# A change to a kernel

A Trainium2 kernel in raw Bass. Each change is traced through the code before it is run; then its result is given, and at the end why.

## The inputs

From the reference program:

~~~python
kernel_name = 'mk_seq_preln_d1_jaxref_r2_fae7c4'
~~~

The reference program's inputs, by name, type and shape:

~~~text
L0_attn_x: float32 [8, 2048, 512]
L0_attn_in_proj_w: float32 [512, 1536]
L0_attn_in_proj_b: float32 [1536]
L0_attn_short_w: float32 [512, 1, 3]
L0_attn_short_b: float32 [512]
L0_attn_fw1: float32 [1, 64]
L0_attn_fb1: float32 [64]
L0_attn_fw2: float32 [64, 128]
L0_attn_fb2: float32 [128]
L0_attn_fw3: float32 [128, 1024]
L0_attn_fb3: float32 [1024]
L0_attn_out_w: float32 [512, 512]
L0_attn_out_b: float32 [512]
L0_ffn_W: float32 [32, 512, 512]
L0_ffn_b: float32 [32, 512]
L0_ffn_ids: int32 [8]
L0_ffn_weights: float32 [8]
~~~

## The kernel

This version passes the check below. Parts that the changes do not touch are left out, as marked.

~~~python
from contextlib import ExitStack
import numpy as np
import concourse.bass as bass
from concourse import mybir
F32 = mybir.dt.float32
F32R = mybir.dt.float32r
I32 = mybir.dt.int32
ALU = mybir.AluOpType
ACT = mybir.ActivationFunctionType
P = 128
B = 8
L = 2048
C = 512
# ... lines 14 to 17 left out
T = 16
SLOTS = 64
ROWS = 2 * SLOTS
KG = 2
GROUPS = SLOTS // KG
GB = B + 1
# ... lines 24 to 26 left out
SUB = 4
# ... lines 28 to 30 left out
EARLY = 2
def stage_matrices():
# ... lines 33 to 62 left out
    half = N2 // 2
# ... lines 64 to 69 left out
    for k in range(1, half):
        fsp[0, :, 0, k], fsp[0, :, 1, k] = c[:, k], -s[:, k]
        isp[0, k, 0, :], isp[1, k, 0, :] = 2 * c[:, k], -2 * s[:, k]
    for k in range(half):
        b = 2 * np.pi * m * (k + 0.5) / N2
        fsp[1, :, 0, half + k], fsp[1, :, 1, half + k] = np.cos(b), -np.sin(b)
        isp[0, half + k, 1, :], isp[1, half + k, 1, :] = 2 * np.cos(b), -2 * np.sin(b)
# ... lines 77 to 108 left out
def by_tile(rows):
    return rows.rearrange("(n h t) c -> h n t c", h=2, t=T)
def pipelined(eng, outer, tiles, stages):
    fill = max(lag for _, lag in stages)
    def step(i, s, last):
        for stage, lag in stages:
            t = s - lag
            if t >= tiles and not last:
                stage(i + 1, t - tiles)
            elif 0 <= t < tiles:
                stage(i, t)
    for s in range(fill):
        step(0, s, False)
    def one_pass(i, last):
        for s in range(fill, tiles + fill):
            step(i, s, last)
    one_pass(0, False)
    with eng.Fori(1, outer - 1) as i:
        one_pass(i, False)
    one_pass(outer - 1, True)
def old(b, t, n):
    return not (isinstance(b, int) and b * T + t < n)
def hyena_adapter_kernel(nc, x, in_w, in_b, short_w, short_b, fw1, fb1, fw2, fb2, fw3, fb3,
                         out_w, out_b, w_ad, b_ad, ids, weights, consts, out):
    ctx = ExitStack()
    spec1 = nc.dram_tensor("spec1", [ROWS * N2, B, C], F32, kind="Internal").ap()
    spec_f = nc.dram_tensor("spec_f", [ROWS * N2, C], F32, kind="Internal").ap()
    spec3 = nc.dram_tensor("spec3", [ROWS * N2, B, C], F32, kind="Internal").ap()
    gate_d = nc.dram_tensor("gate_d", [B, Q, P, SUB * C], F32, kind="Internal").ap()
    first_v = nc.dram_tensor("first_v", [B, C], F32, kind="Internal").ap()
    edge_f = nc.dram_tensor("edge_f", [2, P, T * C], F32, kind="Internal").ap()
    ad_mix = nc.dram_tensor("ad_mix", [P, CT, C], F32, kind="Internal").ap()
    ad_bias = nc.dram_tensor("ad_bias", [P, C], F32, kind="Internal").ap()
    def sem(name):
        return ctx.enter_context(nc.semaphore(name))
    def mm3(pe, out_ps, w_hi, w_lo, d_hi, d_lo, first, last):
        pe.matmul(out_ps, w_hi, d_hi, start=first, stop=False)
        pe.matmul(out_ps, w_hi, d_lo, start=False, stop=False)
        return pe.matmul(out_ps, w_lo, d_hi, start=False, stop=last)
    def prep(fc, mc):
        with ExitStack() as st:
# ... lines 150 to 155 left out
            GR = 5
# ... lines 157 to 161 left out
            late, wide_out = mc["xin"], mc["wide"].rearrange("p s b c -> p (s b) c")
# ... lines 163 to 202 left out
            w_high = sem("p_w_high")
# ... lines 204 to 223 left out
            s1_stored, e0_stored, e1_stored = mc["s1_stored"], mc["e0_stored"], mc["e1_stored"]
# ... lines 225 to 228 left out
            def edge_rows(q, t):
                return edge_f[q][:, t * C:(t + 1) * C]
            @block.sync
            def _(sp):
# ... lines 233 to 240 left out
                for h in range(2):
                    sp.dma_start(fc["xg0"][h * N1:(h + 1) * N1], by_tile(x[0])[h, :, 0:SUB, :]).then_inc(fc["x_in"][0], 16)
# ... lines 243 to 250 left out
                for t in range(T):
# ... lines 252 to 256 left out
                    sp.dma_start(spec_f.rearrange("(r h t) c -> t r h c", h=2, t=T)[t], s1o[:, t % 2]).then_inc(s1_stored[t % 2], 16)
                    if t in W_LOAD_AT:
                        kt = 2 + W_LOAD_AT.index(t)
# ... lines 260 to 263 left out
            def _(pool):
# ... lines 265 to 277 left out
                pool.tensor_tensor(m, fc["mv"][:, 0, :, 0], fc["minus"], ALU.mult).then_inc(fc["pow_step"], 1)
# ... lines 279 to 281 left out
                pool.tensor_tensor(m, m, r, ALU.mult).then_inc(fc["norm_ready"], 1)
                def s1_lows(k):
                    part = slice(k * (T // 4), (k + 1) * (T // 4))
                    pool.wait_ge(s1_high, k + 1)
                    pool.tensor_tensor(fc["s1l"][:, part], s1[:, part], fc["s1h"][:, part].bitcast(F32), ALU.subtract).then_inc(s1_low, 1)
                def w_lows(kt):
                    rows = wraw[:, kt % 2].rearrange("p (c w) -> p c w", w=3)
                    pool.wait_ge(w_high, 2 * kt + 2)
                    pool.tensor_tensor(fc["wvl"][:, kt], rows[:, :, 0], fc["wvh"][:, kt].bitcast(F32), ALU.subtract).then_inc(w_low, 1)
                    pool.tensor_tensor(fc["wgl"][:, kt], rows[:, :, 2], fc["wgh"][:, kt].bitcast(F32), ALU.subtract).then_inc(w_low, 1)
# ... lines 292 to 298 left out
            def _(act):
                act.wait_ge(net_in, 16 * 5)
                for q in range(TQ):
                    cols = slice(q * C, (q + 1) * C)
                    act.activation(h1[:, cols], pos[:, cols], ACT.Gelu, bias=b1c[:], scale=w1c[:]).then_inc(h1_done, 1)
                act.wait_ge(zeroed, 5)
                act.activation(inside_r[:], inside[:], ACT.Copy).then_inc(masks, 1)
                for q in range(TQ):
                    act.wait_ge(h2_ps, q + 1)
                    act.activation(h2[:, 1 + q * C:1 + (q + 1) * C], pA[q % 2][:], ACT.Gelu, bias=b2c[:]).then_inc(h2_done, 1)
                    if q == 1:
                        act.wait_ge(sliced, 2)
                        act.activation(b3hl[:], b3s[:], ACT.Copy).then_inc(bias_high, 1)
                        act.wait_ge(sliced, 3)
                        act.activation(b3ehl[:], b3e[:], ACT.Copy).then_inc(bias_high, 1)
                act.wait_ge(rows_in, 32)
                act.activation(ramp_r[:], ramp, ACT.Copy).then_inc(masks, 1)
# ... lines 316 to 319 left out
                def e1_copy(t):
# ... lines 321 to 323 left out
                    act.activation(e1[:, t % 3], pE[t % 2][:], ACT.Copy).then_inc(e1_done, 1)
                def s1_copy(t):
# ... lines 326 to 328 left out
                    act.activation(s1o[:, t % 2], pS[t % 2][:], ACT.Copy).then_inc(s1_out, 1)
                for e in range(T + LAG):
# ... lines 331 to 334 left out
                    if e in W_AT:
                        kt = W_AT.index(e)
                        rows = wraw[:, kt % 2].rearrange("p (c w) -> p c w", w=3)
                        act.wait_ge(w_in[kt % 2], 16 * (kt // 2 + 1))
                        act.activation(fc["wvh"][:, kt], rows[:, :, 0], ACT.Copy).then_inc(w_high, 1)
                        act.activation(fc["wgh"][:, kt], rows[:, :, 2], ACT.Copy).then_inc(w_high, 1)
                    if e == min(S1_AT):
                        act.wait_ge(mats_in, 64)
                    if e in S1_AT:
                        k = S1_AT.index(e)
                        part = slice(k * (T // 4), (k + 1) * (T // 4))
                        act.activation(fc["s1h"][:, part], s1[:, part], ACT.Copy).then_inc(s1_high, 1)
                    if e == BIAS_AT:
                        act.wait_ge(mats_in, 64)
                        bias = bv3[:].rearrange("p (c w) -> p w c", w=3)
                        act.activation(fc["bvr"][:], bias[:, 0], ACT.Copy)
                        act.activation(fc["bgr"][:], bias[:, 2], ACT.Copy)
            @block.tensor
            def _(pe):
# ... lines 354 to 390 left out
                def stage1(t):
# ... lines 392 to 397 left out
                    for h in range(2):
                        half = slice(h * N1, (h + 1) * N1)
                        end = not (edge_row and h == 1)
                        mm = pe.matmul(pS[t % 2][:, h, :], s1[half, t, :], g[half, t % GR, :], start=True, stop=end)
                    if edge_row:
                        pe.wait_ge(before_done, 1)
                        mm = pe.matmul(pS[t % 2][:, 1, :], s1x[:], g_before[:], start=False, stop=True)
                    mm.then_inc(s1_ps, 1)
# ... lines 406 to 419 left out
            def _(dve):
# ... lines 421 to 425 left out
                dve.tensor_tensor(b3e[:], b3s[:], sbr[0:2 * BR], ALU.mult).then_inc(sliced, 1)
                dve.tensor_tensor(w3e[:], w3s[:], sbr[:], ALU.mult).then_inc(sliced, 1)
                dve.wait_ge(fc["x_in"][0], 32)
# ... lines 429 to 433 left out
                low = slice(BR, 2 * BR)
# ... lines 435 to 444 left out
                for e in range(T + 2):
                    rows = pA[e % 2]
                    dve.wait_ge(H_ps, e + 1)
                    if e < T:
                        if e >= GR:
                            dve.wait_ge(s1_ps, e - GR + 1)
                        dve.tensor_tensor(g[:, e % GR], rows[:], tap[:, 0], ALU.mult).then_inc(tap0, 1)
                    if 1 <= e <= T:
                        if e >= 3:
                            dve.wait_ge(tap01, e - 2)
                        dve.tensor_tensor(gx[:, e % 2], rows[:], tap[:, 1], ALU.mult).then_inc(tap1, 1)
                    if e == 1:
                        dve.tensor_tensor(g_before[:], rows[0:1, :], tap[0:1, 2, :], ALU.mult).then_inc(before_done, 1)
                    if e >= 2:
# ... lines 459 to 462 left out
                        dve.tensor_tensor(gy[:, t % 4], rows[:], tap[:, 2], ALU.mult).then_inc(tap2, 1)
# ... lines 464 to 473 left out
    def front(fc, mc):
        with ExitStack() as st:
# ... lines 476 to 482 left out
            xg, x_in = (fc["xg0"], sb("xg1", [P, SUB, C])), fc["x_in"]
# ... lines 484 to 489 left out
            s1o = mc["wide"].rearrange("p s (h t) c -> p s h t c", h=2)
# ... lines 491 to 503 left out
            ad_in = sem("f_ad_in")
# ... lines 505 to 507 left out
            passed = sem("f_passed")
# ... lines 509 to 522 left out
            s_stored, g_stored = mc["s_stored"], mc["g_stored"]
# ... lines 524 to 531 left out
            def in_prep(b, t):
                return isinstance(b, int) and b * T + t < 2
            @block.sync
            def _(sp):
                sp.dma_start(wgt[:], weights.rearrange("(a n) -> a n", a=1).partition_broadcast(P)).then_inc(ids_in, 16)
                sp.dma_start(idst[:], ids.rearrange("(a n) -> a n", a=1)).then_inc(ids_in, 16)
                def load_adapter(b, t):
                    if t != 1:
                        return
                    if isinstance(b, int) and b == 0:
                        sp.wait_ge(ids_in, 32)
                    which = sp.value_load(idst[0:1, b:b + 1] if isinstance(b, int) else idst[0:1, bass.ds(b, 1)],
# ... lines 544 to 546 left out
                    sp.dma_start(ad_load[:], w_ad[bass.ds(which, 1)].rearrange("a (t p) d -> (a p) t d", p=P)).then_inc(ad_in, 16)
                    sp.dma_start(adb_load[:], b_ad[bass.ds(which, 1)].partition_broadcast(P)).then_inc(ad_in, 16)
                def load_x(b, t):
                    if t % SUB or (isinstance(b, int) and b == 0 and t == 0):
                        return
                    slot = (t // SUB) % 2
                    sp.wait_ge(x_free, group_no(b, t) + 1)
                    for h in range(2):
                        sp.dma_start(xg[slot][h * N1:(h + 1) * N1], by_tile(x[b])[h, :, t:t + SUB, :]).then_inc(x_in[slot], 16)
# ... lines 556 to 559 left out
                def store(b, t):
                    if t % SUB != SUB - 1:
                        return
                    slot = (t // SUB) % 2
                    sp.wait_ge(s_out, tile_no(b, t) + 1)
                    rows = spec1.rearrange("(r h t) b c -> b h r t c", h=2, t=T)[b]
                    for h in range(2):
                        sp.dma_start(rows[h, :, t - SUB + 1:t + 1, :], s1o[:, slot, h]).then_inc(s_stored[slot], 16)
                def store_gate(b, t):
                    if t % SUB != SUB - 1:
                        return
                    slot = (t // SUB) % 2
                    sp.wait_ge(g_out, tile_no(b, t) + 1)
                    sp.sem_inc(passed_sp, 1)
                    sp.dma_start(gate_d[b, t // SUB], gto[:, slot].rearrange("p t c -> p (t c)")).then_inc(g_stored[slot], 16)
                def load_first_groups(b, t):
                    if not (isinstance(b, int) and b == B - 1 and t in (2, 5)):
                        return
                    g = (2, 5).index(t)
                    if g == 0:
                        for slot in range(2):
                            sp.wait_ge(s_stored[slot], 32 * (B - 1) * Q // 2)
                            sp.wait_ge(mc["s1_stored"][slot], 16 * T // 2)
                        for i in range(4):
                            sp.wait_ge(mc["e0_stored"][i], 16 * T // 4)
                        for i in range(3):
# ... lines 586 to 592 stand in the diff
                        sp.wait_ge(ad_used, MIX * B)
                        sp.dma_start(ad_mix, ad_sum[:]).then_inc(ad_stored, 16)
                        sp.dma_start(ad_bias, adb_sum[:]).then_inc(ad_stored, 16)
                pipelined(sp, B, T, [(load_x, 0), (save_v0, 5), (load_adapter, 6), (store_gate, 8), (store, 9), (store_mix, 11), (load_first_groups, 11)])
                sp.wait_ge(ad_stored, 32)
                sp.wait_ge(v0_out, 16 * B)
            @block.scalar
            def _(act):
                def norm(b, t):
                    if in_prep(b, t):
                        return
                    slot = (t // SUB) % 2
# ... lines 605 to 607 left out
                    op = act.activation(xn[:, t % 2], xg[slot][:, t % SUB], ACT.Identity,
                                        bias=shift[:, slot, t % SUB:t % SUB + 1],
                                        scale=rstd[:, slot, t % SUB:t % SUB + 1])
                    op.then_inc(xn_done, 1)
                def nt_high(b, t):
# ... lines 613 to 615 left out
                    act.activation(nth[:, t % 2], psT[t % 2][:].rearrange("p (k r) -> p k r", k=CT), ACT.Copy).then_inc(nt_hi, 1)
                def v_high(b, t):
# ... lines 618 to 620 left out
                    act.activation(vh[:, t % 2], v[:, t % 2], ACT.Copy).then_inc(v_hi, 1)
                def s_copy(b, t):
                    slot = (t // SUB) % 2
                    act.wait_ge(s_ps, tile_no(b, t) + 1)
                    if t % SUB == 0 and old(b, t, 2 * SUB):
                        act.wait_ge(s_stored[slot], 32 * (b * (Q // 2) + t // (2 * SUB)))
                    act.activation(s1o[:, slot, :, t % SUB], psS[t % 2][:], ACT.Copy).then_inc(s_out, 1)
# ... lines 628 to 631 left out
                pipelined(act, B, T, [(s_pair, 5), (nt_high, 3), (v_high, 4), (norm, 1)])
            @block.gpsimd
            def _(pool):
                pool.memset(ad_sum[:], 0.0).then_inc(ad_clear, 1)
                pool.memset(adb_sum[:], 0.0).then_inc(ad_clear, 1)
                def scalars(b, t):
                    if t % SUB or in_prep(b, t):
                        return
                    slot = (t // SUB) % 2
# ... lines 641 to 644 left out
                    pool.tensor_tensor(rstd[:, slot], mv[:, slot, :, 1], eps, ALU.add).then_inc(pow_step, 1)
                    pool.tensor_tensor(shift[:, slot], mv[:, slot, :, 0], minus, ALU.mult).then_inc(pow_step, 1)
                    pool.wait_ge(pow_step, 3 * n + 2)
                    pool.tensor_tensor(rstd[:, slot], rstd[:, slot], power, ALU.pow).then_inc(pow_step, 1)
                    pool.wait_ge(pow_step, 3 * n + 3)
                    pool.tensor_tensor(shift[:, slot], shift[:, slot], rstd[:, slot], ALU.mult).then_inc(norm_ready, 1)
# ... lines 651 to 653 left out
                pipelined(pool, B, T, [(scalars, 0), (v_low, 4)])
            @block.tensor
            def _(pe):
                def turn(b, t):
# ... lines 658 to 660 left out
                    for kt in range(CT):
                        mm = pe.transpose(psT[t % 2][:, kt * P:(kt + 1) * P], xn[:, t % 2, kt * P:(kt + 1) * P], ident[:])
                    mm.then_inc(t_ps, 1)
                def project_v(b, t):
# ... lines 665 to 667 left out
                    for kt in range(CT):
                        mm = mm3(pe, psV[:], nth[:, t % 2, kt], ntl[:, t % 2, kt], wvh[:, kt], wvl[:, kt],
                                 kt == 0, kt == CT - 1)
                    mm.then_inc(v_ps, 1)
                def project_g(b, t):
                    if old(b, t, 1):
                        pe.wait_ge(g_out, tile_no(b, t))
                    for kt in range(CT):
                        mm = mm3(pe, psG[:], nth[:, t % 2, kt], ntl[:, t % 2, kt], wgh[:, kt], wgl[:, kt],
                                 kt == 0, kt == CT - 1)
                    mm.then_inc(g_ps, 1)
                def stage1(b, t):
# ... lines 680 to 682 left out
                    lo, hi = slice(0, N1), slice(N1, P)
                    for half, h in ((lo, 0), (hi, 1)):
                        pe.matmul(psS[t % 2][:, h, :], s1h[half, t, :], vh[half, t % 2, :], start=True, stop=False)
                    for half, h in ((lo, 0), (hi, 1)):
                        pe.matmul(psS[t % 2][:, h, :], s1h[half, t, :], vl[half, t % 2, :], start=False, stop=False)
                    for half, h in ((lo, 0), (hi, 1)):
                        mm = pe.matmul(psS[t % 2][:, h, :], s1l[half, t, :], vh[half, t % 2, :], start=False, stop=True)
                    mm.then_inc(s_ps, 1)
# ... lines 691 to 698 left out
                pipelined(pe, B, T, [(stage1_pair, 5), (turn_pair, 2), (project_v, 4), (project_g, 4)])
            @block.vector
            def _(dve):
                dve.sem_inc(x_free, 2)
                def moments(b, t):
                    if t % SUB or in_prep(b, t):
                        return
                    slot = (t // SUB) % 2
                    n = group_no(b, t)
                    dve.wait_ge(x_in[slot], 32 * (b * (Q // 2) + t // (2 * SUB) + 1))
                    for i in range(SUB):
                        dve.bn_stats(stats[:, slot, i], xg[slot][:, i]).then_inc(bn_step, 1)
# ... lines 711 to 713 left out
                    dve.sem_inc(passed, 1)
                    for i in range(SUB):
                        dve.bn_aggr(mv[:, slot, i], stats[:, slot, i]).then_inc(mv_done, 1)
                def nt_low(b, t):
# ... lines 718 to 720 left out
                    if t % SUB == SUB - 1:
                        dve.sem_inc(x_free, 1)
# ... lines 723 to 729 left out
                def g_bias(b, t):
                    slot = (t // SUB) % 2
                    dve.wait_ge(g_ps, tile_no(b, t) + 1)
                    if t % SUB == 0 and old(b, t, 2 * SUB):
                        dve.wait_ge(g_stored[slot], 16 * (b * (Q // 2) + t // (2 * SUB)))
                    dve.tensor_tensor(gto[:, slot, t % SUB], psG[:], bgr[:], ALU.add).then_inc(g_out, 1)
                def mix(b, t):
                    if t >= MIX:
                        return
                    dve.wait_ge(ad_in, 32 * (b + 1))
# ... lines 740 to 742 left out
                    if isinstance(b, int) and b == 0:
                        dve.wait_ge(ids_in, 32)
                    w = wgt[:, b:b + 1] if isinstance(b, int) else wgt[:, bass.ds(b, 1)]
                    src, dst = (adb_load[:], adb_sum[:]) if t == CT else (ad_load[:, t], ad_sum[:, t])
                    dve.scalar_tensor_tensor(dst, src, w, dst, ALU.mult, ALU.add).then_inc(ad_used, 1)
                pipelined(dve, B, T, [(nt_low, 3), (v_bias, 4), (moments, 0), (g_bias, 4), (mix, 9)])
    def middle(bc, mc):
        with ExitStack() as st:
# ... lines 751 to 754 left out
            RA = 2
            RM = 4
            R2 = 2 * N2
            PAIRS = B // 2
            mats, xin, wo = mc["mats"], mc["xin"], mc["wide"]
            spec = sb("m_spec", [P, 2, 2, KG, C])
            m = sb("m_m", [P, RM, 2, KG, C])
            psA = [ps(f"m_psA{i}", [P, KG, C]) for i in range(RA)]
            psW = [ps(f"m_psW{i}", [P, 2, C]) for i in range(2)]
            wraw = bc["res"]
            passed = sem("m_passed")
# ... lines 766 to 772 stand in the diff
            f_done = sem("m_f_done")
            m_done = sem("m_m_done")
            w_ps = sem("m_w_ps")
            w_out = sem("m_w_out")
# ... lines 777 to 782 stand in the diff
            half = (slice(0, R2), slice(R2, P))
# ... lines 784 to 790 stand in the diff
                if isinstance(g, int):
                    return spec_dram[g * P:(g + 1) * P]
                return spec_dram[bass.ds(g * P, P)]
            @block.sync
            def _(sp):
                for slot in range(2):
                    sp.wait_ge(mc["s_stored"][slot], 32 * B * Q // 2)
                for g in range(2):
                    sp.dma_start(xin[:, g, B - 1], rows_of(spec1, g)[:, B - 1]).then_inc(last_in[g], 16)
                for slot in range(2):
                    sp.wait_ge(mc["g_stored"][slot], 16 * B * Q // 2)
# ... lines 802 to 820 stand in the diff
                for t in range(EARLY):
                    sp.dma_start(bc["gin"][:, t], gate_d[0, t // SUB].rearrange("p (s c) -> s p c", s=SUB)[t % SUB]).then_inc(bc["g_in"][t], 16)
                    for h in range(2):
                        sp.dma_start(bc["xin"][h * N1:(h + 1) * N1, t], by_tile(x[0])[h, :, t]).then_inc(bc["x_in"][t], 16)
                sp.wait_ge(low, 1)
                sp.dma_start(wraw[:], ad_mix).then_inc(bc["ad_in"], 16)
                for par in range(2):
                    sp.wait_ge(stored[0][par], 16 * GROUPS // 2)
                for t in range(EARLY):
                    sp.dma_start(bc["fin"][:, t], spec3.rearrange("(r h t) b c -> b t r h c", h=2, t=T)[0, t]).then_inc(bc["f_in"][t], 16)
            @block.gpsimd
            def _(pool):
                pool.wait_ge(high, 1)
                pool.tensor_tensor(bc["wol"][:], wraw[:], bc["woh"][:].bitcast(F32), ALU.subtract).then_inc(low, 1)
# ... lines 835 to 871 stand in the diff
                        pe.wait_ge(w_out, n - 1)
                    for part in range(2):
                        pe.wait_ge(m_done, 2 * n + part + 1)
                        pe.sem_inc(passed, 1)
                        whole = (back_w, swap_w)[part]
                        ws = ((back_first, swap_first)[part] if first else whole, whole)
                        for slot in range(KG):
                            for q in range(2):
                                mm = pe.matmul(psW[pair % 2][half[slot], q, :], ws[slot][half[q]],
# ... lines 881 to 905 stand in the diff
                        act.wait_ge(mc["s_stored"][par], 32 * B * Q // 2)
                    if pair % 2 == 0 and not at_first(i, s, 2):
                        act.wait_ge(stored[pair // 2][par], 16 * i)
                    act.activation(wo[:, par, 2 * pair:2 * pair + 2, :], psW[pair % 2][:], ACT.Copy).then_inc(w_out, 1)
                    if pair % 2:
# ... lines 911 to 941 stand in the diff
            def sb(name, shape, dt=F32):
                return st.enter_context(nc.sbuf_tensor(name, shape, dt))
            def ps(name):
                return st.enter_context(nc.psum_tensor(name, [P, C], F32))
            s4, woh, wol, wfh, wfl, v0_first, bor, bfr, ident = (
                bc[k] for k in ("s4", "woh", "wol", "wfh", "wfl", "v0_first", "bor", "bfr", "ident"))
            edge_a, fin, gin, xin, res = (bc[k] for k in ("edge_a", "fin", "gin", "xin", "res"))
            corr = sb("b_corr", [P, 2, C])
            o = sb("b_o", [P, 2, C])
# ... lines 951 to 957 left out
            v0 = sb("b_v0", [P, B, C])
            edge_b = sb("b_edge_b", [P, T - EARLY, 2, C])
# ... lines 960 to 971 left out
            edge_in, v0_in, f_in, g_in, x_in = (bc[k] for k in ("edge_in", "v0_in", "f_in", "g_in", "x_in"))
# ... lines 973 to 976 left out
            passed = sem("b_passed")
# ... lines 978 to 1004 left out
            def early(b, t):
                return isinstance(b, int) and b == 0 and t < EARLY
            def edge(q, t):
                return edge_a[:, t, q] if t < EARLY else edge_b[:, t - EARLY, q]
            TURN_AT = (1, 3)
            def turned_at(b, t):
                if isinstance(b, int) and b == 0 and t in TURN_AT:
                    return range(2 * TURN_AT.index(t), 2 * TURN_AT.index(t) + 2)
                return ()
# ... lines 1014 to 1026 stand in the diff
                        sp.dma_start(v0[:, k], first_v[k].rearrange("(a c) -> a c", a=1).partition_broadcast(P)).then_inc(v0_in, 16)
                def load_conv(b, t):
                    if early(b, t):
                        return
                    if old(b, t, 2):
                        sp.wait_ge(c_ps, no(b, t) - 1)
                    sp.dma_start(fin[:, t % 2], spec3.rearrange("(r h t) b c -> b t r h c", h=2, t=T)[b, t]).then_inc(f_in[t % 2], 16)
                def load_gate(b, t):
                    if early(b, t):
                        return
# ... lines 1037 to 1039 left out
                def load_x(b, t):
# ... lines 1041 to 1044 left out
                    for h in range(2):
                        sp.dma_start(xin[h * N1:(h + 1) * N1, t % D], by_tile(x[b])[h, :, t]).then_inc(x_in[t % D], 16)
                pipelined(sp, B, T, [(load_conv, 0), (load_edges, 0), (load_gate, 0), (load_x, 0), (load_v0, 0)])
            @block.gpsimd
            def _(pool):
# ... lines 1050 to 1053 left out
                pool.wait_ge(bc["rows_in"], 32)
                def scalars(b, t):
                    pool.wait_ge(mv_done, no(b, t) + 1)
                    if old(b, t, 2):
                        pool.wait_ge(z_done, no(b, t) - 1)
                    r, m = rstd[:, t % 2:t % 2 + 1], shift[:, t % 2:t % 2 + 1]
                    pool.tensor_tensor(r, mv[:, 1:2], eps[:], ALU.add).then_inc(pow_step, 1)
                    pool.tensor_tensor(m, mv[:, 0:1], minus[:], ALU.mult).then_inc(pow_step, 1)
                    pool.wait_ge(pow_step, 3 * no(b, t) + 2)
                    pool.tensor_tensor(r, r, power[:], ALU.pow).then_inc(pow_step, 1)
                    pool.wait_ge(pow_step, 3 * no(b, t) + 3)
                    pool.tensor_tensor(m, m, r, ALU.mult).then_inc(norm_ready, 1)
                def correct(b, t):
# ... lines 1067 to 1073 stand in the diff
                    v0b = v0_first[:] if at_start else v0[:, b] if isinstance(b, int) else v0[:, bass.ds(b, 1)].rearrange("p a c -> p (a c)")
                    pool.tensor_tensor(corr[:, t % 2], edge(0, t), v0b, ALU.mult).then_inc(corr_step, 1)
                    pool.wait_ge(corr_step, no(b, t) + 1)
                    pool.tensor_tensor(corr[:, t % 2], edge(1, t), corr[:, t % 2], ALU.subtract).then_inc(corr_done, 1)
                def bias_y(b, t):
                    pool.wait_ge(y_done, no(b, t) + 1)
                    if old(b, t, D):
                        pool.wait_ge(res_done, no(b, t) - D + 1)
                    pool.tensor_tensor(yb[:, t % D], y[:, t % 2], bfr[:], ALU.add).then_inc(yb_done, 1)
                pipelined(pool, B, T, [(correct, 0), (scalars, 3), (bias_y, 3)])
            @block.scalar
            def _(act):
                def o_high(b, t):
# ... lines 1087 to 1089 left out
                    act.activation(oh[:, t % 2], psP[:], ACT.Copy).then_inc(o_hi, 1)
# ... lines 1091 to 1096 left out
                def z_high(b, t):
# ... lines 1098 to 1100 left out
                    act.activation(zh[:, t % 2], psT[:], ACT.Copy).then_inc(z_hi, 1)
# ... lines 1102 to 1105 left out
                def w_high(b, t):
                    for d in turned_at(b, t):
                        act.wait_ge(wf_ps, d + 1)
                        act.activation(wfh[:, d], psF[d % 2][:], ACT.Copy).then_inc(wf_hi, 1)
                pipelined(act, B, T, [(z_high, 4), (o_high, 1), (norm, 3), (w_high, 0), (store, 6)])
                for i in range(D):
                    act.wait_ge(out_stored[i], 32 * B * T // D)
            @block.tensor
            def _(pe):
                pe.wait_ge(bc["s4_in"], 16)
                pe.wait_ge(bc["ident_in"], 16)
                def turn_w(b, t):
                    for d in turned_at(b, t):
                        if d == 0:
                            pe.wait_ge(bc["ad_in"], 16)
                        if d >= 2:
                            pe.wait_ge(wf_lo, d - 1)
                        for ot in range(CT):
                            mm = pe.transpose(psF[d % 2][:, ot * P:(ot + 1) * P], res[:, ot, d * P:(d + 1) * P], ident[:])
                        mm.then_inc(wf_ps, 1)
                def conv(b, t):
# ... lines 1127 to 1129 left out
                    for h in range(2):
                        mm = pe.matmul(psC[t % 2][h * N1:(h + 1) * N1, :], s4[:, h * T + t, :], fin[:, t % 2, h, :], start=True, stop=True)
                    mm.then_inc(c_ps, 1)
# ... lines 1133 to 1136 left out
                def turn_o(b, t):
# ... lines 1138 to 1140 left out
                    for ct in range(CT):
                        mm = pe.transpose(psP[:, ct * P:(ct + 1) * P], o[:, t % 2, ct * P:(ct + 1) * P], ident[:])
                    mm.then_inc(p_ps, 1)
                def project(b, t):
# ... lines 1145 to 1147 left out
                    for ct in range(CT):
                        mm = mm3(pe, psO[t % 2][:], oh[:, t % 2, ct * P:(ct + 1) * P], ol[:, t % 2, ct * P:(ct + 1) * P],
                                 woh[:, ct], wol[:, ct], ct == 0, ct == CT - 1)
                    mm.then_inc(o_ps, 1)
                def turn_z(b, t):
# ... lines 1153 to 1155 left out
                    for ct in range(CT):
                        mm = pe.transpose(psT[:, ct * P:(ct + 1) * P], z[:, t % 2, ct * P:(ct + 1) * P], ident[:])
                    mm.then_inc(t_ps, 1)
                def adapt(b, t):
                    pe.wait_ge(z_lo, no(b, t) + 1)
                    if isinstance(b, int) and b * T + t == 0:
# ... lines 1162 to 1164 left out
                    for ct in range(CT):
                        mm = mm3(pe, psF[t % 2][:], zh[:, t % 2, ct * P:(ct + 1) * P], zl[:, t % 2, ct * P:(ct + 1) * P],
                                 wfh[:, ct], wfl[:, ct], ct == 0, ct == CT - 1)
                    mm.then_inc(ff_ps, 1)
                pipelined(pe, B, T, [(conv_pair, 0), (turn_w, 0), (adapt, 5), (turn_z, 4), (turn_o, 1), (project, 2)])
            @block.vector
            def _(dve):
                dve.wait_ge(bc["rows_in"], 32)
# ... lines 1173 to 1176 left out
                def bias_x(b, t):
                    dve.wait_ge(x_in[t % D], 32 * (b * (T // D) + t // D + 1))
                    dve.tensor_tensor(xin[:, t % D], xin[:, t % D], bor[:], ALU.add).then_inc(xb_done, 1)
                def gate(b, t):
# ... lines 1181 to 1187 left out
                    dve.tensor_tensor(o[:, t % 2], corr[:, t % 2], gin[:, t % 2], ALU.mult).then_inc(o_done, 1)
# ... lines 1189 to 1191 left out
                def residual(b, t):
# ... lines 1193 to 1197 left out
                    dve.tensor_tensor(y[:, t % 2], psO[t % 2][:], xin[:, t % D], ALU.add).then_inc(y_done, 1)
# ... lines 1199 to 1203 left out
                    dve.sem_inc(passed, 1)
# ... lines 1205 to 1214 left out
                pipelined(dve, B, T, [(gate, 1), (residual, 3), (z_low, 4), (o_low, 1), (finish, 5), (bias_x, 0), (w_low, 0)])
    with ExitStack() as st:
        def hold(name, shape, dt=F32):
            return st.enter_context(nc.sbuf_tensor(name, shape, dt))
        fc = {
# ... lines 1220 to 1223 left out
            "xg0": hold("xg0", [P, SUB, C]), "x_in": [sem(f"f_x_in{i}") for i in range(2)], "xn": hold("xn", [P, 2, C]),
# ... lines 1225 to 1230 left out
        for name in ("power_set", "bn_step", "mv_done", "pow_step", "norm_ready", "xn_done"):
            fc[name] = sem("f_" + name)
        both = ExitStack()
        def hold_right(name, shape, dt=F32):
            return both.enter_context(nc.sbuf_tensor(name, shape, dt, side="right"))
        hold_right("right_pad", [P, 8])
        mc = {
            "xin": hold_right("m_xin", [P, 2, GB, C]), "mats": hold_right("mats", [P, 20 * N2]),
            "wide": hold_right("wide_out", [P, 2, B, C]),
            "s_stored": [sem(f"f_s_stored{i}") for i in range(2)], "g_stored": [sem(f"f_g_stored{i}") for i in range(2)],
# ... lines 1241 to 1246 stand in the diff
    with ExitStack() as st:
        def hold(name, shape, dt=F32):
            return st.enter_context(nc.sbuf_tensor(name, shape, dt))
        bc = {
            "s4": hold("b_s4", [P, N2, N1]),
            "woh": hold("woh", [P, CT, C], F32R), "wol": hold("wol", [P, CT, C], F32R),
            "wfh": hold("wfh", [P, CT, C], F32R), "wfl": hold("wfl", [P, CT, C], F32R),
            "v0_first": hold("b_v0_first", [P, C]), "bor": hold("bor", [P, C]), "bfr": hold("bfr", [P, C]),
            "ident": hold("b_ident", [P, P]),
            "fin": hold("b_fin", [P, 2, 2, C]), "gin": hold("b_gin", [P, 2, C]), "xin": hold("b_xin", [P, D, C]),
# ... lines 1257 to 1263 stand in the diff
        middle(bc, mc)
        both.close()
        back(bc)
_INS = ['L0_attn_x', 'L0_attn_in_proj_w', 'L0_attn_in_proj_b', 'L0_attn_short_w', 'L0_attn_short_b', 'L0_attn_fw1',
        'L0_attn_fb1', 'L0_attn_fw2', 'L0_attn_fb2', 'L0_attn_fw3', 'L0_attn_fb3', 'L0_attn_out_w', 'L0_attn_out_b',
        'L0_ffn_W', 'L0_ffn_b', 'L0_ffn_ids', 'L0_ffn_weights']
def kernel(**inputs):
    import concourse.bacc as _bacc
    from concourse.bass_utils import run_bass_kernel_spmd as _run
    nc = _bacc.Bacc("TRN2", target_bir_lowering=False, num_devices=1)
# ... lines 1274 to 1282 left out
    out = nc.dram_tensor("out_0_dram", (B, L, C), F32, kind="ExternalOutput").ap()
# ... lines 1284 to 1286 left out
~~~

## The check

Each version is built for the chip and then run in the instruction-level simulator with its race detector on. The run must end, and the outputs must be finite and agree with the reference within bounds. A version can fail by a data race, a semaphore race, a deadlock, NaN or inf, wrong values, a read of memory that it has not written, or a refusal by the build. The simulator fills memory that was never written with NaN and refuses most reads of bytes that still belong to an earlier tile. The race detector takes semaphore waits and drains, with what follows from them, as order. Queue order serves between TensorE's matmuls and transposes, except in the row-tile case below; on another engine it does not order a compute instruction's write after an earlier compute instruction's read, whatever the distance. It also counts as data races, when nothing orders them, two engines on one PSUM bank and 32-partition quadrant, reads included; two matmuls from different row tiles of one tiling mode into one bank and quadrant; and two Pool instructions in which different Q7 cores both read or both write the same 16 partitions, the cores being counted from each operand's start partition. A wait on an engine's compute instruction covers its earlier compute instructions. Most reads of SBUF or PSUM bytes last written under another tensor's name are refused, padding included.

## Change 1, to the kernel above

~~~diff
--- before.py
+++ after.py
@@ -586,7 +586,7 @@
                             sp.wait_ge(mc["e1_stored"][i], 16 * len(range(i, T, 3)))
                         sp.dma_start(mc["mats"][:], consts["mid"]).then_inc(mc["mats_in"], 16)
                     rows = slice(g * P, (g + 1) * P)
-                    sp.dma_start(mc["xin"][:, g, B], spec_f[rows]).then_inc(mc["early_in"][g], 16)
+                    sp.dma_start(mc["xin"][:, g, B], spec_f[rows]).then_inc(mc["filter_in"][g], 16)
                     sp.dma_start(mc["xin"][:, g, 0:B - 1], spec1[rows, 0:B - 1]).then_inc(mc["early_in"][g], 16)
                 def store_mix(b, t):
                     if isinstance(b, int) and b == B - 1 and t == MIX:
@@ -766,7 +766,7 @@
             w_in = sem("m_w_in")
             high = sem("m_high")
             low = sem("m_low")
-            x_in = [sem(f"m_x_in{i}") for i in range(2)]
+            x_in = [[sem(f"m_x_in{k}{i}") for i in range(2)] for k in range(2)]
             last_in = [sem(f"m_last_in{i}") for i in range(2)]
             a_ps = sem("m_a_ps")
             f_ps = sem("m_f_ps")
@@ -777,6 +777,8 @@
             stored = bc["spec_stored"]
             block = st.enter_context(nc.Block())
             GS = 2 + PAIRS
+            PAIR_AT = (0, 1, 3, 5)
+            FILTER_AT = (2, 4)
             S = 2 * GS
             (data_first, data_w, same_first, same_w, cross_first, cross_w, back_first, back_w,
              swap_first, swap_w) = (mats[:, k * R2:(k + 1) * R2] for k in range(10))
@@ -784,7 +786,7 @@
             def group(i, s):
                 return i * 2 + s // GS
             def pair_no(i, s):
-                return group(i, s) * PAIRS + s % GS - 2
+                return group(i, s) * PAIRS + PAIR_AT.index(s % GS)
             def at_first(i, s, groups=1):
                 return isinstance(i, int) and i == 0 and s // GS < groups
             def rows_of(spec_dram, g):
@@ -802,19 +804,21 @@
                 def load(i, s):
                     if s % GS or at_first(i, s, 2):
                         return
-                    par = s // GS
-                    sp.wait_ge(a_ps, (group(i, s) - 1) * PAIRS)
-                    sp.dma_start(xin[:, par, B], rows_of(spec_f, group(i, s))).then_inc(x_in[par], 16)
-                    sp.dma_start(xin[:, par, 0:B], rows_of(spec1, group(i, s))).then_inc(x_in[par], 16)
+                    par, g = s // GS, group(i, s)
+                    sp.wait_ge(f_ps, 2 * g - 2)
+                    sp.dma_start(xin[:, par, B], rows_of(spec_f, g)).then_inc(mc["filter_in"][par], 16)
+                    for k in range(2):
+                        batches = slice(k * B // 2, (k + 1) * B // 2)
+                        sp.wait_ge(a_ps, 4 * g - 6 + 2 * k)
+                        sp.dma_start(xin[:, par, batches], rows_of(spec1, g)[:, batches]).then_inc(x_in[k][par], 16)
                 def load_w(i, s):
                     if isinstance(i, int) and i > 0 and s == 0:
                         sp.dma_start(wraw[:], out_w.rearrange("(k p) c -> p k c", p=P)).then_inc(w_in, 16)
                 pipelined(sp, GROUPS // 2, S, [(load, 0), (load_w, 0)])
                 sp.dma_start(bc["s4"][:], consts["s4"]).then_inc(bc["s4_in"], 16)
                 sp.dma_start(bc["v0_first"][:], first_v[0].rearrange("(a c) -> a c", a=1).partition_broadcast(P)).then_inc(bc["v0_in"], 16)
-                for t in range(EARLY):
-                    for q in range(2):
-                        sp.dma_start(bc["edge_a"][:, t, q], edge_f[q][:, t * C:(t + 1) * C]).then_inc(bc["edge_in"][t], 16)
+                for q in range(2):
+                    sp.dma_start(bc["edge_a"][:, :, q], edge_f[q][:, 0:EARLY * C].rearrange("p (t c) -> p t c", t=EARLY)).then_inc(bc["edge_in"][0], 16)
                 sp.dma_start(bc["bor"][:], out_b.rearrange("(a c) -> a c", a=1).partition_broadcast(P)).then_inc(bc["rows_in"], 16)
                 sp.dma_start(bc["bfr"][:], ad_bias).then_inc(bc["rows_in"], 16)
                 sp.dma_start(bc["ident"][:], consts["ident"]).then_inc(bc["ident_in"], 16)
@@ -835,37 +839,59 @@
             @block.tensor
             def _(pe):
                 pe.wait_ge(mc["mats_in"], 16)
-                def forward(i, s):
-                    par, k = s // GS, s % GS
-                    first = at_first(i, s)
-                    g = group(i, s)
-                    if k == 0:
-                        if at_first(i, s, 2):
-                            pe.wait_ge(mc["early_in"][par], 32)
-                        else:
-                            pe.wait_ge(x_in[par], 32 * i)
-                        if not first:
-                            pe.wait_ge(m_done, 2 * (g * PAIRS - 1))
-                    elif k == 1:
-                        if not first:
-                            pe.wait_ge(m_done, 2 * g * PAIRS)
-                    else:
-                        if k == GS - 1 and at_first(i, s, 2):
-                            pe.wait_ge(last_in[par], 16)
-                        if k < 4:
-                            pe.wait_ge(f_done, 2 * g + k - 1)
-                        else:
-                            pe.wait_ge(m_done, 2 * (pair_no(i, s) - 1))
-                    w = ((same_first if first else same_w) if k == 0 else (cross_first if first else cross_w) if k == 1
-                         else data_first if first else data_w)
+                def pair_products(g, par, pair, w, ps_a):
                     pe.sem_inc(passed, 1)
                     for q in range(2):
                         for slot in range(KG):
-                            mm = pe.matmul(psA[k % RA][half[q], slot, :], w[half[slot]],
-                                           xin[half[slot], par, B if k < 2 else 2 * (k - 2) + q, :], start=True, stop=True)
-                    mm.then_inc(f_ps if k < 2 else a_ps, 1)
+                            mm = pe.matmul(ps_a[half[q], slot, :], w[half[slot]], xin[half[slot], par, 2 * pair + q, :],
+                                           start=True, stop=True)
+                    mm.then_inc(a_ps, 1)
+                def filter_products(par, w, ps_a):
+                    pe.sem_inc(passed, 1)
+                    for q in range(2):
+                        for slot in range(KG):
+                            mm = pe.matmul(ps_a[half[q], slot, :], w[half[slot]], xin[half[slot], par, B, :],
+                                           start=True, stop=True)
+                    mm.then_inc(f_ps, 1)
+                def forward(i, s):
+                    par, k = s // GS, s % GS
+                    g = group(i, s)
+                    first = at_first(i, s)
+                    if k in PAIR_AT:
+                        pair = PAIR_AT.index(k)
+                        if at_first(i, s, 2):
+                            if pair == 0:
+                                pe.wait_ge(mc["early_in"][par], 16)
+                            if pair == PAIRS - 1:
+                                pe.wait_ge(last_in[par], 16)
+                        elif pair % 2 == 0:
+                            pe.wait_ge(x_in[pair // 2][par], 16 * i)
+                        if pair == 0:
+                            pe.wait_ge(f_done, 2 * g + (1 if first else 2))
+                        elif pair == 1 and first:
+                            pe.wait_ge(f_done, 2)
+                        else:
+                            pe.wait_ge(m_done, 8 * g + (0, 0, 4, 6)[pair])
+                        pair_products(g, par, pair, data_first if first else data_w, psA[k % RA])
+                        return
+                    part = FILTER_AT.index(k)
+                    if isinstance(g, int) and g == GROUPS - 1:
+                        return
+                    if part == 0:
+                        nxt = 1 - par
+                        if at_first(i, s):
+                            pe.wait_ge(mc["filter_in"][nxt], 16)
+                        else:
+                            pe.wait_ge(mc["filter_in"][nxt], 16 * (i + 1) if par == 0 else 16 * (i + 2))
+                        pe.wait_ge(m_done, 8 * g + 2)
+                    else:
+                        pe.wait_ge(f_done, 2 * g + 3)
+                    filter_products(1 - par, (same_w, cross_w)[part], psA[k % RA])
                 def inverse(i, s):
-                    pair = s % GS - 2
+                    k = s % GS
+                    if k not in PAIR_AT:
+                        return
+                    pair = PAIR_AT.index(k)
                     n = pair_no(i, s)
                     first = at_first(i, s)
                     if not (first and pair < 2):
@@ -881,25 +907,26 @@
                                                m[half[q], pair % RM, part, slot, :],
                                                start=part == 0, stop=part == 1)
                     mm.then_inc(w_ps, 1)
-                def inverse_early(i, s):
-                    if 2 <= s % GS < GS - 1:
-                        inverse(i, s)
-                def inverse_last(i, s):
-                    if s % GS == GS - 1:
-                        inverse(i, s)
-                pipelined(pe, GROUPS // 2, S, [(forward, 0), (inverse_early, 2), (inverse_last, 3)])
+                pe.wait_ge(mc["filter_in"][0], 16)
+                filter_products(0, same_first, psA[0])
+                filter_products(0, cross_first, psA[1])
+                pipelined(pe, GROUPS // 2, S, [(forward, 0), (inverse, 2)])
             @block.scalar
             def _(act):
                 def spectrum(i, s):
                     k = s % GS
-                    if k >= 2:
-                        return
-                    act.wait_ge(f_ps, 2 * group(i, s) + k + 1)
-                    if not at_first(i, s, 2):
-                        act.wait_ge(m_done, 2 * (group(i, s) - 1) * PAIRS)
-                    act.activation(spec[:, s // GS, k], psA[k][:], ACT.Copy).then_inc(f_done, 1)
+                    g = group(i, s)
+                    if k not in FILTER_AT or isinstance(g, int) and g == GROUPS - 1:
+                        return
+                    part, par = FILTER_AT.index(k), 1 - s // GS
+                    act.wait_ge(f_ps, 2 * g + part + 3)
+                    if not at_first(i, s):
+                        act.wait_ge(m_done, 8 * g)
+                    act.activation(spec[:, par, part], psA[part][:], ACT.Copy).then_inc(f_done, 1)
                 def out_copy(i, s):
-                    par, pair = s // GS, s % GS - 2
+                    if s % GS not in PAIR_AT:
+                        return
+                    par, pair = s // GS, PAIR_AT.index(s % GS)
                     n = pair_no(i, s)
                     act.wait_ge(w_ps, n + 1)
                     if pair == 0 and at_first(i, s, 2):
@@ -911,31 +938,29 @@
                         batches = slice(2 * pair - 2, 2 * pair + 2)
                         act.wait_ge(w_out, n + 1)
                         act.dma_start(rows_of(spec3, group(i, s))[:, batches], wo[:, par, batches]).then_inc(stored[pair // 2][par], 16)
-                def out_early(i, s):
-                    if 2 <= s % GS < GS - 1:
-                        out_copy(i, s)
-                def out_last(i, s):
-                    if s % GS == GS - 1:
-                        out_copy(i, s)
                 def w_high(i, s):
                     if isinstance(i, int) and i > 0 and s == GS:
                         act.wait_ge(w_in, 16)
                         act.activation(bc["woh"][:], wraw[:], ACT.Copy).then_inc(high, 1)
-                pipelined(act, GROUPS // 2, S, [(spectrum, 0), (out_early, 2), (out_last, 3), (w_high, 3)])
+                for part in range(2):
+                    act.wait_ge(f_ps, part + 1)
+                    act.activation(spec[:, 0, part], psA[part][:], ACT.Copy).then_inc(f_done, 1)
+                pipelined(act, GROUPS // 2, S, [(spectrum, 0), (out_copy, 2), (w_high, 3)])
             @block.vector
             def _(dve):
                 def product(i, s):
                     par, k = s // GS, s % GS
-                    if k < 2:
-                        return
+                    if k not in PAIR_AT:
+                        return
+                    pair = PAIR_AT.index(k)
                     n = pair_no(i, s)
                     dve.wait_ge(a_ps, n + 1)
                     for part in range(2):
-                        if k == 2:
+                        if pair == 0:
                             dve.wait_ge(f_done, 2 * group(i, s) + part + 1)
                         if part == 0 and not at_first(i, s):
                             dve.wait_ge(w_ps, n - RM + 1)
-                        dve.tensor_tensor(m[:, (k - 2) % RM, part], psA[k % RA][:], spec[:, par, part], ALU.mult).then_inc(m_done, 1)
+                        dve.tensor_tensor(m[:, pair % RM, part], psA[k % RA][:], spec[:, par, part], ALU.mult).then_inc(m_done, 1)
                 pipelined(dve, GROUPS // 2, S, [(product, 0)])
     def back(bc):
         with ExitStack() as st:
@@ -1014,13 +1039,14 @@
             @block.sync
             def _(sp):
                 def load_edges(b, t):
-                    if not (isinstance(b, int) and b == 0) or t < EARLY:
+                    if not (isinstance(b, int) and b == 0) or t < EARLY or t % 2:
                         return
                     if t == EARLY:
                         for par in range(2):
                             sp.wait_ge(bc["spec_stored"][1][par], 16 * GROUPS // 2)
                     for q in range(2):
-                        sp.dma_start(edge(q, t), edge_f[q][:, t * C:(t + 1) * C]).then_inc(edge_in[t], 16)
+                        sp.dma_start(edge_b[:, t - EARLY:t - EARLY + 2, q],
+                                     edge_f[q][:, t * C:(t + 2) * C].rearrange("p (t c) -> p t c", t=2)).then_inc(edge_in[t // 2], 16)
                 def load_v0(b, t):
                     if isinstance(b, int) and b == 0 and t >= T - B + 1:
                         k = t - (T - B)
@@ -1067,7 +1093,7 @@
                     if old(b, t, 2):
                         pool.wait_ge(o_done, no(b, t) - 1)
                     pool.sem_inc(passed_pool, 1)
-                    pool.wait_ge(edge_in[t], 32)
+                    pool.wait_ge(edge_in[t // 2], 32)
                     at_start = isinstance(b, int) and b == 0
                     if t == 0:
                         pool.wait_ge(v0_in, 16 if at_start else 16 * B)
@@ -1241,6 +1267,7 @@
             "s1_stored": [sem(f"p_s1_stored{i}") for i in range(2)],
             "e0_stored": [sem(f"p_e0_stored{i}") for i in range(4)], "e1_stored": [sem(f"p_e1_stored{i}") for i in range(3)],
             "mats_in": sem("m_mats_in"), "early_in": [sem(f"m_early_in{i}") for i in range(2)],
+            "filter_in": [sem(f"m_filter_in{i}") for i in range(2)],
         }
         prep(fc, mc)
         front(fc, mc)
@@ -1257,7 +1284,7 @@
             "edge_a": hold("b_edge_a", [P, EARLY, 2, C]), "res": hold("b_res", [P, D, C]),
             "spec_stored": [[sem(f"m_stored{k}{i}") for i in range(2)] for k in range(2)],
             "s4_in": sem("b_s4_in"), "v0_in": sem("b_v0_in"), "rows_in": sem("b_rows_in"), "ident_in": sem("b_ident_in"),
-            "ad_in": sem("b_ad_in"), "edge_in": [sem(f"b_edge_in{i}") for i in range(T)],
+            "ad_in": sem("b_ad_in"), "edge_in": [sem(f"b_edge_in{i}") for i in range(T // 2)],
             "f_in": [sem(f"b_f_in{i}") for i in range(2)], "g_in": [sem(f"b_g_in{i}") for i in range(2)],
             "x_in": [sem(f"b_x_in{i}") for i in range(D)],
         }
~~~

### Trace

1. Hunks, in order.
- Front `load_first_groups`: the `spec_f` load into `xin[:, g, B]` now increments `filter_in[g]`; `early_in[g]` now gets only 16.
- `x_in` becomes `x_in[k][par]`, four semaphores.
- `PAIR_AT = (0, 1, 3, 5)`, `FILTER_AT = (2, 4)`; `pair_no` uses the index.
- SP `load`: filter gated by `f_ps`, two batch halves gated by `a_ps`.
- Edge loads: one DMA per `q` for two tiles, `edge_in` halved.
- PE: `pair_products`, `filter_products`, a new `forward`, a prologue for group 0's filter, `inverse` at one lag.
- ACT: `spectrum` at k = 2 and 4, a prologue, `out_copy` at lag 2.
- DVE `product`: indexed by `PAIR_AT`.
- Back: `load_edges` only on even t, `correct` waits `edge_in[t // 2]`.
- Dictionaries: `filter_in` added, `edge_in` has `T // 2` entries.

2. Constants. GROUPS = 64/2 = 32, B = 8, PAIRS = 4, GS = 6, S = 12, RA = 2. `half = (slice(0, R2), slice(R2, P))`. A `psA` tile is [P, 2, 512] F32, 4 KiB per partition, so two banks each. `RA = 2` is unchanged, so `psA[k % RA]` alternates: k=0 psA[0], k=1 psA[1], k=2 psA[0], k=3 psA[1], k=4 psA[0], k=5 psA[1].

3. Front semaphores. Does anything still need 32 on `early_in`? The PE waits `early_in[par]` at 16 for pair 0; the only remaining increment is the `spec1[rows, 0:B - 1]` load, 16. The prologue waits `filter_in[0]` at 16, met by group 0's filter load. At g=0, part 0, `nxt = 1` and `filter_in[1]` is waited at 16. All three are met by the front's own DMAs.

4. SP loads. Group 2 (i=1, par 0): `f_ps` >= 2, reached by the prologue's two increments, so group 0's filter row has been read. Its first half waits `a_ps` >= 4*2-6 = 2, pairs 0 and 1 of group 0; the second half waits 4, all four pairs. Group 3: `f_ps` >= 4, `a_ps` 6 then 8. PE side: at g=1 (i=0, par 1), `nxt = 0` and the wait is 16*(0+2) = 32, meaning front plus group 2. At g=2 (i=1, par 0) it is 16*2 = 32 on `filter_in[1]`, front plus group 3. At i=7, par 1, g=15: 16*9 = 144 on `filter_in[0]`, for groups 0,2,...,16, nine loads. `x_in[0][0]` at group 2 is waited at 16, one load. Each new load follows the PE consumption that waited on the previous value, so no wait can be met by a wrong load here.

5. PE waits for a slot on group g, and the order they impose. Pair 0 into psA[0]: `f_done` >= 2g+2 (the previous group's last filter copy). Pair 1 into psA[1]: `m_done` >= 8g, past pair 3 of g-1. Filter part 0 into psA[0]: `m_done` >= 8g+2, past pair 0. Pair 2 into psA[1]: 8g+4, past pair 1. Filter part 1 into `psA[4 % 2]` = psA[0]: `f_done` >= 2g+3, past the copy of part 0. Pair 3 into psA[1]: 8g+6, past pair 2. At g=0 pair 0 needs `f_done` 1 and pair 1 needs 2, both from the prologue copies. The writer side is consistent: both steady-state filter parts live in psA[0].

6. Which tile does the reader of part 1 take? The line is `act.activation(spec[:, par, part], psA[part][:], ACT.Copy).then_inc(f_done, 1)`, with `part, par = FILTER_AT.index(k), 1 - s // GS`. At k=2 part is 0 and it reads psA[0], which is what was written. At k=4 part is 1 and it reads psA[1]. The filter product of part 1 was written to psA[0]. psA[1] at that time holds pair 2's data products (k=3), or pair 3's. In the prologue the PE writes psA[0] and psA[1] explicitly, so `psA[part]` fits there only.

7. Is this ACT read of psA[1] ordered against its other users? Take g=0, k=4. ACT waits `f_ps` >= 2*0+1+3 = 4; the `m_done` wait is skipped at first. `f_ps` 4 is raised by the PE's part 1 matmuls, which follow pair 2's matmuls on the PE, so pair 2's write is before the read. DVE's pair 2 product waits `a_ps` >= 3 and reads `psA[3 % 2]` = psA[1] twice. Part 1's PE wait is `f_done` >= 3, from ACT, and says nothing about `m_done` 5 or 6. Thus ACT and DVE both read the same banks and quadrants with no edge between them, which the check counts as a race; the Trainium skill's PSUM page also states that read against read in one bank and quadrant collides.

8. Pair 3's matmuls next. PE step 4 issues filter part 1, `inverse(2)` returns, and step 5 issues `forward(5)`: wait `m_done` >= 6, then writes psA[1]. No wait on `f_done` 4 stands between. `m_done` 6 comes from DVE, whose pair 2 product waits only `a_ps` and `w_ps` (skipped at first). So ACT's read of psA[1] and the PE's write of psA[1] are unordered too. The first wait that covers the ACT copy is group 1's pair 0, `f_done` >= 4, which comes later. In a middle group g=10 the ACT copy also waits `m_done` >= 80, pair 3 of group 9, still below pair 2's 85 and 86. The race repeats there.

9. Apart from order, values: `spec[:, par, 1]` for groups 1 to 31 receives data products instead of the cross filter spectrum, so the products and `spec3` would be wrong even if timing were kind.

10. Remaining places. Deadlock: at group 0, PE step 5 needs `m_done` 6, DVE needs `a_ps` 3 only; ACT step 3 `out_copy(1)` needs `w_ps` 2, raised by `inverse(1)` after `forward(3)`, which needs only `m_done` 4. No cycle shows. Last group: part 0 and part 1 return at g=31 on both PE and ACT, where i is the integer 15 in the last pass.

11. Edges. `edge_in[0]` gets two DMAs, 32; `edge_in[1..7]` each two, 32; `pool.wait_ge(edge_in[t // 2], 32)` agrees, and `edge_b[:, t-2:t, q]` at t=14 is 12:14 of 14. Both sides of each DMA are [P, 2, C]. SBUF does not grow, and the semaphore count falls by 8 - 2 - 2 = 4. Nothing here adds a fault.

12. Weighing. The mismatch of steps 6 to 8 stands first: in group 0, ACT's copy from psA[1] is unordered with DVE's pair 2 reads and with the PE's pair 3 write on the same banks. That lacks an ordering edge on every schedule, so the race detector should report it before any comparison. The wrong spectrum of step 9 is certain too, but only shows at the output check. Forecast: a data race on PSUM, with wrong values behind it.

Verdict before the run: it fails with a data race (chance of passing: 3 in 100).

### Result

The version failed with a data race.

~~~text
PsumBankConflict: PSUM bank conflict (core 0): Activation READ(m_psA1) and the earlier DVE READ(m_psA1) both use PSUM bank 2, partitions 0-31, and nothing orders them: the earlier instruction is DVE instruction #774 and engine Activation is only synchronized with DVE instructions through #772.
Prior Instruction I-5734 : DVE TensorTensor out=[dt.float32@m_m_set+5120:[[8192, 128], [1, 1024]]] in=[dt.float32@m_psA1_set:[[1024, 128], [1, 1024]], dt.float32@m_spec_set+1024:[[4096, 128], [1, 1024]]] op=AluOpType.mult  update:S[m_m_done]++1
Current Instruction I-5539 : ACT Activation wait:S[m_f_ps]>=4 out=[dt.float32@m_spec_set+3072:[[4096, 128], [1, 1024]]] in=[dt.float32@m_psA1_set:[[1024, 128], [1, 1024]], 0, 1, 0] func=ActivationFunctionType.Copy  update:S[m_f_done]++1
~~~

## Trying a fix

Steps 6 and 7 found it: the Activation read of m_psA1 after m_f_ps>=4 is `spectrum` at k = 4 through `psA[part]`, and DVE #774 is pair 2's product. The repair must make `spectrum` read the tile `forward` wrote, `psA[k % RA]`; the prologue's `psA[part]` already fits.

~~~diff
--- before.py
+++ after.py
@@ -923,5 +923,5 @@
                     if not at_first(i, s):
                         act.wait_ge(m_done, 8 * g)
-                    act.activation(spec[:, par, part], psA[part][:], ACT.Copy).then_inc(f_done, 1)
+                    act.activation(spec[:, par, part], psA[k % RA][:], ACT.Copy).then_inc(f_done, 1)
                 def out_copy(i, s):
                     if s % GS not in PAIR_AT:
~~~

Both filter copies now read psA[0]. Part 0 follows `m_done` 8g+2, part 1 follows `f_done` 2g+3, and the next pair 0 follows `f_done` 2g+4, so every neighbour on these banks is ordered. psA[1] passes only between PE and DVE after the prologue. No count or space changes. The recounted load and inverse waits show no cycle; a second fault in the large rewrite, hidden until now, is the remaining risk. Chance of passing: 88 in 100.

The patched version passed the check.

The run confirms that reading `psA[k % RA]` removes the race on m_psA1 and that the rest of change 1 passes with it. The race on pair 3's write and the wrong spectrum were not run separately, and the patched version was not run on a chip. The patch cures the fault with no wait added and no part of the change given up. No other printed place needs mending.

## Why change 1 failed

The deciding rule is the stated check's: two engines on one PSUM bank and quadrant need an order, reads included. The Trainium skill's PSUM page says that colliding ScalarE and VectorE reads raise an error on trn2 and mostly return wrong data. The wrong tile is read whatever the timing, so the results would be wrong on a chip too. Before the change the filter stood at k = 0 and 1, where part and `k % RA` agree.

The trace in hindsight. The forecast was right. Steps 6 and 7 decided it and hold. The race with PE's pair 3 write (step 8) and the wrong spectrum for groups 1 to 31 (step 9) follow from the code but were not run on their own; the patched version has neither, since it reads psA[0] there. It keeps every other hunk and passed, which settles in the simulator the questions of deadlock, loads and edge semaphores in steps 3, 4, 10 and 11.

To carry over. When a stage is moved to other steps of a schedule whose PSUM tile is chosen by step number modulo the ring, recompute the tile index on the writer and on every reader: an index by part that agreed at the old steps, or in a prologue, can name another tile.
